# Three id banks in PSUM shared by VectorE and ScalarE, an extra round of distances prepared ahead, and the distance and output buffers folded into other SBUF tensors

A Trainium2 kernel in raw Bass, reviewed for correctness before it was run.

## The reference

~~~python
import numpy as np
import jax
import jax.numpy as jnp
def _softmax(x, axis=-1):
    return jax.nn.softmax(x, axis=axis)
def _gelu(x):
    return jax.nn.gelu(x, approximate=True)
def _silu(x):
    return jax.nn.silu(x)
def _sigmoid(x):
    return jax.nn.sigmoid(x)
def _layernorm(x, axis=-1, eps=1e-05):
    m = jnp.mean(x, axis=axis, keepdims=True)
    v = jnp.var(x, axis=axis, keepdims=True)
    return (x - m) / jnp.sqrt(v + eps)
def _scatter_add(tgt, idx, src, axis=0):
    return tgt.at[idx].add(src)
def _segment_sum(src, seg, n):
    return jax.ops.segment_sum(src, seg, n)
kernel_name = 'mk_dlrm_tower_d1_rec_r8_7f6306'
def setup_inputs(seed: int=0):
    np.random.seed(seed)
    _w = jnp.asarray
    def _rec_inputs():
        import jax
        import jax.numpy as jnp
        _tk = jax.random.key(seed)
        ids = jnp.stack([jax.random.randint(jax.random.fold_in(_tk, 200 + f), (512,), 0, v, jnp.int32) for f, v in enumerate([125000, 1000, 12500, 12500, 12500, 1250, 1000, 12500, 12500, 1250, 12500, 12500, 1250, 12500, 1000, 1250, 1250, 1250, 1000, 1000, 1000, 1000, 1000, 1250, 1250, 1250])], axis=1)
        tbl_0 = 0.05 * jax.random.normal(jax.random.fold_in(_tk, 500 + 0), (125000, 128), jnp.float32)
        tbl_1 = 0.05 * jax.random.normal(jax.random.fold_in(_tk, 500 + 1), (1000, 128), jnp.float32)
        tbl_2 = 0.05 * jax.random.normal(jax.random.fold_in(_tk, 500 + 2), (12500, 128), jnp.float32)
        tbl_3 = 0.05 * jax.random.normal(jax.random.fold_in(_tk, 500 + 3), (12500, 128), jnp.float32)
        tbl_4 = 0.05 * jax.random.normal(jax.random.fold_in(_tk, 500 + 4), (12500, 128), jnp.float32)
        tbl_5 = 0.05 * jax.random.normal(jax.random.fold_in(_tk, 500 + 5), (1250, 128), jnp.float32)
        tbl_6 = 0.05 * jax.random.normal(jax.random.fold_in(_tk, 500 + 6), (1000, 128), jnp.float32)
        tbl_7 = 0.05 * jax.random.normal(jax.random.fold_in(_tk, 500 + 7), (12500, 128), jnp.float32)
        tbl_8 = 0.05 * jax.random.normal(jax.random.fold_in(_tk, 500 + 8), (12500, 128), jnp.float32)
        tbl_9 = 0.05 * jax.random.normal(jax.random.fold_in(_tk, 500 + 9), (1250, 128), jnp.float32)
        tbl_10 = 0.05 * jax.random.normal(jax.random.fold_in(_tk, 500 + 10), (12500, 128), jnp.float32)
        tbl_11 = 0.05 * jax.random.normal(jax.random.fold_in(_tk, 500 + 11), (12500, 128), jnp.float32)
        tbl_12 = 0.05 * jax.random.normal(jax.random.fold_in(_tk, 500 + 12), (1250, 128), jnp.float32)
        tbl_13 = 0.05 * jax.random.normal(jax.random.fold_in(_tk, 500 + 13), (12500, 128), jnp.float32)
        tbl_14 = 0.05 * jax.random.normal(jax.random.fold_in(_tk, 500 + 14), (1000, 128), jnp.float32)
        tbl_15 = 0.05 * jax.random.normal(jax.random.fold_in(_tk, 500 + 15), (1250, 128), jnp.float32)
        tbl_16 = 0.05 * jax.random.normal(jax.random.fold_in(_tk, 500 + 16), (1250, 128), jnp.float32)
        tbl_17 = 0.05 * jax.random.normal(jax.random.fold_in(_tk, 500 + 17), (1250, 128), jnp.float32)
        tbl_18 = 0.05 * jax.random.normal(jax.random.fold_in(_tk, 500 + 18), (1000, 128), jnp.float32)
        tbl_19 = 0.05 * jax.random.normal(jax.random.fold_in(_tk, 500 + 19), (1000, 128), jnp.float32)
        tbl_20 = 0.05 * jax.random.normal(jax.random.fold_in(_tk, 500 + 20), (1000, 128), jnp.float32)
        tbl_21 = 0.05 * jax.random.normal(jax.random.fold_in(_tk, 500 + 21), (1000, 128), jnp.float32)
        tbl_22 = 0.05 * jax.random.normal(jax.random.fold_in(_tk, 500 + 22), (1000, 128), jnp.float32)
        tbl_23 = 0.05 * jax.random.normal(jax.random.fold_in(_tk, 500 + 23), (1250, 128), jnp.float32)
        tbl_24 = 0.05 * jax.random.normal(jax.random.fold_in(_tk, 500 + 24), (1250, 128), jnp.float32)
        tbl_25 = 0.05 * jax.random.normal(jax.random.fold_in(_tk, 500 + 25), (1250, 128), jnp.float32)
        _rk = jax.random.fold_in(_tk, 7)
        r_dense_features = -0.000520686 + 1.00062 * jax.random.normal(jax.random.fold_in(_rk, 101), (512, 128), jnp.float32)
        W_top1 = 0.0405887 * jax.random.normal(jax.random.fold_in(_tk, 801), (607, 512), jnp.float32)
        W_top2 = 0.0441942 * jax.random.normal(jax.random.fold_in(_tk, 802), (512, 256), jnp.float32)
        W_top3 = 0.0625 * jax.random.normal(jax.random.fold_in(_tk, 803), (256, 1), jnp.float32)
        b_top1 = jnp.zeros((512,), jnp.float32)
        b_top2 = jnp.zeros((256,), jnp.float32)
        return (r_dense_features, ids, tbl_0, tbl_1, tbl_2, tbl_3, tbl_4, tbl_5, tbl_6, tbl_7, tbl_8, tbl_9, tbl_10, tbl_11, tbl_12, tbl_13, tbl_14, tbl_15, tbl_16, tbl_17, tbl_18, tbl_19, tbl_20, tbl_21, tbl_22, tbl_23, tbl_24, tbl_25, W_top1, b_top1, W_top2, b_top2, W_top3)
    r_dense_features, ids, tbl_0, tbl_1, tbl_2, tbl_3, tbl_4, tbl_5, tbl_6, tbl_7, tbl_8, tbl_9, tbl_10, tbl_11, tbl_12, tbl_13, tbl_14, tbl_15, tbl_16, tbl_17, tbl_18, tbl_19, tbl_20, tbl_21, tbl_22, tbl_23, tbl_24, tbl_25, W_top1, b_top1, W_top2, b_top2, W_top3 = _rec_inputs()
    def _L0_rec_setup():
        import jax, jax.numpy as jnp
        import numpy as np
        F = 26
        N = F + 1
        _TRIU_I, _TRIU_J = np.triu_indices(N, k=1)
        key = jax.random.key(seed)
        k1, k2 = jax.random.split(key)
        B, D = (2048, 128)
        dense_features = jax.random.normal(k1, (B, D), dtype=jnp.float32)
        sparse_features = jax.random.normal(k2, (B, F, D), dtype=jnp.float32)
        return {'dense_features': dense_features, 'sparse_features': sparse_features}
    _L0_rec_all = _L0_rec_setup()
    _L0_rec_in = {k: v for k, v in _L0_rec_all.items() if k in ()}
    del _L0_rec_all
    return {'r_dense_features': r_dense_features, 'ids': ids, 'tbl_0': tbl_0, 'tbl_1': tbl_1, 'tbl_2': tbl_2, 'tbl_3': tbl_3, 'tbl_4': tbl_4, 'tbl_5': tbl_5, 'tbl_6': tbl_6, 'tbl_7': tbl_7, 'tbl_8': tbl_8, 'tbl_9': tbl_9, 'tbl_10': tbl_10, 'tbl_11': tbl_11, 'tbl_12': tbl_12, 'tbl_13': tbl_13, 'tbl_14': tbl_14, 'tbl_15': tbl_15, 'tbl_16': tbl_16, 'tbl_17': tbl_17, 'tbl_18': tbl_18, 'tbl_19': tbl_19, 'tbl_20': tbl_20, 'tbl_21': tbl_21, 'tbl_22': tbl_22, 'tbl_23': tbl_23, 'tbl_24': tbl_24, 'tbl_25': tbl_25, 'W_top1': W_top1, 'b_top1': b_top1, 'W_top2': W_top2, 'b_top2': b_top2, 'W_top3': W_top3}
def reference(r_dense_features, ids, tbl_0, tbl_1, tbl_2, tbl_3, tbl_4, tbl_5, tbl_6, tbl_7, tbl_8, tbl_9, tbl_10, tbl_11, tbl_12, tbl_13, tbl_14, tbl_15, tbl_16, tbl_17, tbl_18, tbl_19, tbl_20, tbl_21, tbl_22, tbl_23, tbl_24, tbl_25, W_top1, b_top1, W_top2, b_top2, W_top3):
    import jax
    import jax.numpy as jnp
    def _L0_rec_ref(dense_features, sparse_features):
        import jax, jax.numpy as jnp
        import numpy as np
        F = 26
        N = F + 1
        _TRIU_I, _TRIU_J = np.triu_indices(N, k=1)
        combined = jnp.concatenate([dense_features[:, None, :], sparse_features], axis=1)
        interactions = jnp.einsum('bnd,bmd->bnm', combined, combined)
        interactions_flat = interactions[:, _TRIU_I, _TRIU_J]
        return jnp.concatenate([dense_features, interactions_flat], axis=1)
    e = jnp.stack([tbl_0[ids[:, 0]], tbl_1[ids[:, 1]], tbl_2[ids[:, 2]], tbl_3[ids[:, 3]], tbl_4[ids[:, 4]], tbl_5[ids[:, 5]], tbl_6[ids[:, 6]], tbl_7[ids[:, 7]], tbl_8[ids[:, 8]], tbl_9[ids[:, 9]], tbl_10[ids[:, 10]], tbl_11[ids[:, 11]], tbl_12[ids[:, 12]], tbl_13[ids[:, 13]], tbl_14[ids[:, 14]], tbl_15[ids[:, 15]], tbl_16[ids[:, 16]], tbl_17[ids[:, 17]], tbl_18[ids[:, 18]], tbl_19[ids[:, 19]], tbl_20[ids[:, 20]], tbl_21[ids[:, 21]], tbl_22[ids[:, 22]], tbl_23[ids[:, 23]], tbl_24[ids[:, 24]], tbl_25[ids[:, 25]]], axis=1)
    z = _L0_rec_ref(r_dense_features, e)
    z = z.reshape(z.shape[0], -1)
    h = jnp.concatenate([z, r_dense_features], axis=1)
    h = jnp.maximum(h @ W_top1 + b_top1, 0.0)
    h = jnp.maximum(h @ W_top2 + b_top2, 0.0)
    y = h @ W_top3
    return y
_drawn_inputs = setup_inputs
def setup_inputs(seed=0):
    import zlib
    import numpy as np
    out = dict(_drawn_inputs(seed))
    spreads = {'b_top1': (0.0, 0.1), 'b_top2': (0.0, 0.1)}
    factors = {}
    for name, (base, spread) in spreads.items():
        noise = np.random.default_rng([zlib.crc32(name.encode()), seed]).standard_normal(out[name].shape)
        drawn = base * np.exp(spread * noise) if base else spread * noise
        out[name] = jnp.asarray(drawn.astype(out[name].dtype))
    for name, factor in factors.items():
        out[name] = (out[name] * factor).astype(out[name].dtype)
    return out
~~~

## The kernel before

This version passed the check below.

~~~python
from contextlib import ExitStack
import concourse.bass as bass
from concourse import mybir
F32 = mybir.dt.float32
I32 = mybir.dt.int32
U32 = mybir.dt.uint32
F32R = mybir.dt.float32r
ALU = mybir.AluOpType
ACT = mybir.ActivationFunctionType
P = 128
B = 512
D = 128
F = 26
N = F + 1
TILES = B // P
H1, H2 = 512, 256
QUAD = 32
QUADS = P // QUAD
BLOCKS = P // QUADS
CHUNKS = 4
REPEAT = 5
ROWS = N + REPEAT
UNDER = [(0, 11, 5, ROWS), (1, 2, 1, ROWS), (2, 6, 1, ROWS), (3, 22, 1, ROWS)]
OVER = [(0, 1, 5, 7), (1, 12, 1, 15), (2, 17, 1, 21), (3, 7, 1, 10)]
TABLE_ROWS = [125000, 1000, 12500, 12500, 12500, 1250, 1000, 12500, 12500, 1250, 12500, 12500, 1250,
              12500, 1000, 1250, 1250, 1250, 1000, 1000, 1000, 1000, 1000, 1250, 1250, 1250]
LOOKED_UP = 10
TP = 125
SPREAD = 112
by_size = sorted(range(F), key=lambda f: TABLE_ROWS[f])
LOOKUPS = by_size[:LOOKED_UP]
GATHERED = by_size[LOOKED_UP:]
LAST = LOOKED_UP - 1
HALVED = LOOKED_UP - 2
DENSE_SLOT = REPEAT
GATHERED_SLOTS = list(range(DENSE_SLOT + 1, DENSE_SLOT + 1 + len(GATHERED)))
LOOKED_UP_SLOTS = [n for n in range(N) if n != DENSE_SLOT and n not in GATHERED_SLOTS]
SLOT_TABLE = [None] * N
for n, f in list(zip(GATHERED_SLOTS, GATHERED)) + list(zip(LOOKED_UP_SLOTS, LOOKUPS)):
    SLOT_TABLE[n] = f
NBLK = [TABLE_ROWS[f] // TP for f in LOOKUPS]
MAX_BLOCKS = max(NBLK)
SIZES = sorted(set(NBLK))
RAW = 3
PARTS = 2
HOT = 22
BY_SCALAR = 2
PER_COMPARE = 4
FIRST_COMPARE = 2
SUMS = 2
FIRST_HOT = [sum(NBLK[:j]) for j in range(LOOKED_UP)]
BY_VECTOR = [n - BY_SCALAR for n in NBLK]
assert all(TABLE_ROWS[f] % TP == 0 for f in LOOKUPS)
PER_GROUP = 4
GROUPS = [GATHERED_SLOTS[a:a + PER_GROUP] for a in range(0, len(GATHERED), PER_GROUP)]
NG = len(GROUPS)
TURNS = [(t, g) for t in range(TILES) for g in range(NG)]
def runs(slots):
    out = []
    for i, n in enumerate(slots):
        if i and n == slots[i - 1] + 1:
            out[-1][2] = n + 1
        else:
            out.append([i, n, n + 1])
    return out
QUARTERS = H1 // P
WIDE = 2 * QUAD
BANKS = 4
RUN = BLOCKS // BANKS
PAIRS = P // 2
KEEP = 2
AHEAD = 3
WEIGHTS_AFTER = LAST
TURN_AFTER = [1, 2, 3, 4, 5, 6, 7, 8]
LOOK_TURNS = []
for j in range(HALVED):
    LOOK_TURNS += [("look", j)] + [("turn", n) for n, after in enumerate(TURN_AFTER) if after == j]
    if j == 0:
        LOOK_TURNS += [("dense", 0)]
ONE_BANK = 12
VECTOR_TURNS = [1, 3, 5, 7, 8, 9, 10, 11, 12, 13, 14, 15]
TENSOR_STEPS = LOOK_TURNS + [
    ("turn", 7), ("look half", 0), ("turn", 8), ("products", 0), ("look half", 1), ("turn", 9), ("turn", 10),
    ("products", 1), ("turn", 11), ("layer1", 0), ("turn", 12), ("products", 2), ("turn", 13), ("layer2", 0), ("layer1", 1),
    ("turn", 14), ("most of layer1", 2), ("turn", 15), ("rest of layer1", 2), ("products", 3), ("layer2", 1),
    ("layer2", 2), ("last layer1", 3), ("layer3", 0), ("layer3", 1), ("layer3", 2), ("layer2", 3), ("layer3", 3),
]
VECTOR_STEPS = [
    ("turn", 7), ("turn", 8), ("products", 0), ("turn", 9), ("turn", 10), ("weights", 0), ("products", 1),
    ("turn", 11), ("turn", 12), ("products", 2), ("turn", 13), ("turn", 14), ("turn", 15), ("products", 3),
    ("layer3", 0), ("layer3", 1), ("layer3", 2), ("layer2", 3), ("layer3", 3),
]
SCALAR_STEPS = [
    ("products", 0), ("look half", 1), ("products", 1), ("layer1", 0), ("products", 2), ("layer2", 0), ("layer1", 1),
    ("layer1", 2), ("products", 3), ("layer2", 1), ("layer2", 2), ("layer1", 3), ("layer2", 3),
]
def product_rows():
    held = {}
    for k, m, step, rows in UNDER + OVER:
        for c in range(CHUNKS):
            for n in range(rows):
                held[c, QUAD * k + n] = (n if n < N else n - N, m + c * step)
    where, seen = {}, set()
    for at, (n, m) in sorted(held.items()):
        if n != m and (min(n, m), max(n, m)) not in seen:
            seen.add((min(n, m), max(n, m)))
            where[at] = (n, m)
    assert len(seen) == N * (N - 1) // 2
    return where
def dlrm_tower(nc, dense, idx_rows, ids_look, tables, w1, w2, small, out):
    with ExitStack() as ctx:
        def sb(name, shape, dt=F32):
            return ctx.enter_context(nc.sbuf_tensor(name, shape, dt))
        def psum(name, shape):
            return ctx.enter_context(nc.psum_tensor(name, shape, F32))
        def sem(name):
            return ctx.enter_context(nc.semaphore(name))
        idx = sb("idx", [P, TILES, F], I32)
        dense_rows = sb("dense_rows", [P, TILES, D])
        vecs = sb("vecs", [P, KEEP, NG, PER_GROUP, D])
        vecs_t = sb("vecs_t", [P, TILES, PAIRS, ROWS, 2])
        dense_t = sb("dense_t", [P, TILES, P])
        ident = sb("ident", [P, P])
        w1_sb = sb("w1_sb", [P, 2 + CHUNKS, H1])
        w2_sb = sb("w2_sb", [P, H1 // P, H2])
        small_sb = sb("small_sb", [P, 8])
        b1_col, b2_col, w3_col = small_sb[:, 0:4], small_sb[:, 4:6], small_sb[:, 6:8]
        prods = sb("prods", [P, 2, CHUNKS, P])
        h1 = sb("h1", [P, 2, H1 // P, P])
        h2 = sb("h2", [P, TILES, H2 // P, P])
        ids_rows = sb("ids_rows", [LOOKED_UP, B], I32)
        ids_rows_f = sb("ids_rows_f", [LOOKED_UP, B], F32R)
        pick = sb("pick", [LOOKED_UP, LOOKED_UP, P], F32R)
        row_of = sb("row_of", [P, len(SIZES), MAX_BLOCKS])
        table = sb("table", [P, RAW, MAX_BLOCKS, D])
        table_hi = sb("table_hi", [P, PARTS, MAX_BLOCKS, D], F32R)
        table_lo = sb("table_lo", [P, PARTS, MAX_BLOCKS, D], F32R)
        one_hot = sb("one_hot", [P, HOT, B], F32R)
        distance = sb("distance", [P, BY_SCALAR, B])
        one = sb("one", [P, 1])
        warm = sb("warm", [P, 1])
        y_sb = distance[0:1, 0, :]
        bank = psum("bank", [P, 2 * BANKS, 512])
        turned = [bank[:, 2 + i, :].rearrange("p (s r) -> p s r", r=P) for i in range(2)]
        gram_cols = bank[:, BANKS:, 0:2 * N * RUN].rearrange("p k (m b) -> p k m b", b=RUN)
        looked_up = [bank[:, j % SUMS, :] for j in range(LOOKED_UP)]
        ids_for_dve = [bank[:, BANKS + i, :] for i in range(2)]
        ids_for_act = [bank[:, BANKS + 2 + i, :] for i in range(2)]
        h1_banks = [bank[:, i, :].rearrange("p (o r) -> p o r", r=P) for i in (1, BANKS + 2, BANKS + 3, 0)]
        def h1_ps(t, o):
            return h1_banks[o][:, 0, :] if t == TILES - 1 else h1_banks[0 if t % 2 else 3][:, o, :]
        def h2_ps(t, o):
            return turned[1 - o][:, 0, :] if t == TILES - 1 else turned[1][:, o, :]
        y_ps = [bank[0:1, BANKS + i, 0:P] for i in range(2)]
        idx_in = sem("idx_in")
        dense_in = sem("dense_in")
        w_in = sem("w_in")
        row_in = sem("row_in")
        pick_ok = sem("pick_ok")
        row_f_ok = sem("row_f_ok")
        ids_ps_ok = sem("ids_ps_ok")
        dense_ok = sem("dense_ok")
        dense_out = sem("dense_out")
        half_ok = sem("half_ok")
        table_in = [sem(f"table_in{i}") for i in range(RAW)]
        rows_ok = sem("rows_ok")
        hi_ok = sem("hi_ok")
        lo_ok = sem("lo_ok")
        one_ok = sem("one_ok")
        hot_dve = sem("hot_dve")
        hot_act = sem("hot_act")
        distance_ok = sem("distance_ok")
        hot_used = sem("hot_used")
        look_out = sem("look_out")
        gathered = [[sem(f"gathered{t}_{g}") for g in range(NG)] for t in range(TILES)]
        ident_zero = sem("ident_zero")
        ident_ok = sem("ident_ok")
        w_dense_ok = sem("w_dense_ok")
        turned_ok = sem("turned_ok")
        slots_act = sem("slots_act")
        slots_dve = sem("slots_dve")
        gram_ok = sem("gram_ok")
        prods_dve = sem("prods_dve")
        prods_act = sem("prods_act")
        h1_ok = sem("h1_ok")
        h1_out = sem("h1_out")
        h2_ok = sem("h2_ok")
        h2_out = sem("h2_out")
        h2_dve = sem("h2_dve")
        y_ok = sem("y_ok")
        y_out = sem("y_out")
        stored = sem("stored")
        BY_ENGINE = (QUADS // 2) * (len(UNDER) + len(OVER))
        def looked(j):
            return FIRST_HOT[j] + NBLK[j]
        def pieces(n):
            return len(runs(GROUPS[n % NG]))
        def bank_of_turn(n):
            return n % 2 if n < ONE_BANK else 0
        def outs(by_vector, n):
            return sum(pieces(i) for i in range(n + 1) if (i in VECTOR_TURNS) == by_vector)
        def turn_is_out(engine, n):
            if n in VECTOR_TURNS:
                engine.wait_ge(slots_dve, outs(True, n))
            else:
                engine.wait_ge(slots_act, outs(False, n))
        def tile_is_out(engine, t):
            n = NG * (t + 1) - 1
            engine.wait_ge(slots_dve, outs(True, n))
            engine.wait_ge(slots_act, outs(False, n))
            engine.wait_ge(dense_out, 2)
        def load_table(engine, j):
            f = LOOKUPS[j]
            rows = tables[f].rearrange("(p c) d -> p c d", p=TP)
            if j >= RAW:
                engine.wait_ge(lo_ok, j - RAW + 1)
            for a, b in [(0, SPREAD), (SPREAD, TP)]:
                engine.dma_start(table[a:b, j % RAW, 0:NBLK[j], :], rows[a:b]).then_inc(table_in[j % RAW], 16)
        def copy_slots(engine, copy, done, n):
            t, g = TURNS[n]
            engine.wait_ge(turned_ok, n + 1)
            slots = GROUPS[g]
            src = turned[bank_of_turn(n)].rearrange("d s (r x) -> d s r x", x=2)
            for i, a, b in runs(slots):
                copy(vecs_t[:, t, :, a:b, :].rearrange("d r s x -> d s r x"), src[:, i:i + b - a]).then_inc(done, 1)
        def copy_products(engine, copy, done, t, quads):
            engine.wait_ge(gram_ok, t + 1)
            if t >= 2:
                engine.wait_ge(h1_ok, QUARTERS * (t - 1))
            def move(q, k, m, step, rows):
                g, x = q // 2, q % 2
                m += x * N
                at = WIDE * x + QUAD * g
                src = gram_cols[QUAD * q:QUAD * q + rows, :, m:m + (CHUNKS - 1) * step + 1:step, :]
                dst = prods[QUAD * k:QUAD * k + rows, t % 2, :, at:at + QUAD]
                return copy(dst.rearrange("p c (k b) -> p c k b", k=BANKS), src.rearrange("p k c b -> p c k b"))
            for q in quads:
                for part in UNDER:
                    move(q, *part).then_inc(done, 1)
            for i, q in enumerate(quads):
                for n, part in enumerate(OVER):
                    engine.wait_ge(done, BY_ENGINE * t + len(UNDER) * i + n + 1)
                    move(q, *part).then_inc(done, 1)
        block = ctx.enter_context(nc.Block())
        @block.sync
        def _(sp):
            sp.dma_start(idx[:], idx_rows).then_inc(idx_in, 16)
            load_table(sp, 0)
            load_table(sp, 1)
            sp.dma_start(dense_rows[:], dense).then_inc(dense_in, 16)
            load_table(sp, 2)
            for j in range(3, LOOKED_UP):
                load_table(sp, j)
                if j == WEIGHTS_AFTER:
                    sp.dma_start(w1_sb[:], w1).then_inc(w_in, 16)
                    sp.dma_start(w2_sb[:], w2).then_inc(w_in, 16)
                    sp.dma_start(small_sb[:], small).then_inc(w_in, 16)
            sp.wait_ge(y_out, TILES)
            sp.dma_start(out.rearrange("b o -> o b"), y_sb).then_inc(stored, 16)
            sp.wait_ge(stored, 16)
        @block.gpsimd
        def _(pool):
            def gather(t, g):
                n = NG * t + g
                if n > AHEAD:
                    pool.wait_ge(turned_ok, n - AHEAD)
                for i, s in enumerate(GROUPS[g]):
                    f = SLOT_TABLE[s]
                    nc.gpsimd.indirect_dma_start(
                        out=vecs[:, t % KEEP, g, i, :], out_offset=None, in_=tables[f],
                        in_offset=bass.IndirectOffsetOnAxis(
                            ap=idx[:, t, f:f + 1].bitcast(U32), axis=0),
                    ).then_inc(gathered[t][g], 16)
            nc.gpsimd.memset(ident[:], 0.0).then_inc(ident_zero, 1)
            pool.wait_ge(ident_zero, 1)
            nc.gpsimd.affine_select(out=ident[:], in_=ident[:], compare_op=ALU.not_equal, fill=1.0, base=0,
                                    pattern=[[-1, P]], channel_multiplier=1).then_inc(ident_ok, 1)
            for i, nb in enumerate(SIZES):
                nc.gpsimd.iota(row_of[:, i, 0:nb], pattern=[[1, nb]], base=0, channel_multiplier=nb,
                               allow_small_or_imprecise_dtypes=True).then_inc(rows_ok, 1)
            pool.wait_ge(idx_in, 16)
            for t, g in TURNS:
                gather(t, g)
        @block.tensor
        def _(pe):
            def pairs_copied(t):
                pe.wait_ge(prods_dve, BY_ENGINE * (t + 1))
                pe.wait_ge(prods_act, BY_ENGINE * (t + 1))
            def quarter1_dense(t, o):
                nc.tensor.matmul(h1_ps(t, o), w1_sb[:, 0, o * P:(o + 1) * P], dense_t[:, t, :], start=True, stop=False)
            def quarter1_pairs(t, o):
                for c in range(CHUNKS):
                    mm = nc.tensor.matmul(h1_ps(t, o), w1_sb[:, 2 + c, o * P:(o + 1) * P], prods[:, t % 2, c, :],
                                          start=False, stop=(c == CHUNKS - 1))
                mm.then_inc(h1_ok, 1)
            def mlp1(t, quarters):
                for o in quarters:
                    if o == 0:
                        pairs_copied(t)
                        if t == 0:
                            pe.wait_ge(w_in, 48)
                            pe.wait_ge(w_dense_ok, 1)
                            pe.wait_ge(look_out, LOOKED_UP + SUMS)
                        else:
                            pe.wait_ge(h1_out, QUARTERS * (t - 1))
                    quarter1_dense(t, o)
                    quarter1_pairs(t, o)
            def mlp1_last():
                t = TILES - 1
                pe.wait_ge(h1_out, QUARTERS * (t - 1))
                quarter1_dense(t, 0)
                pairs_copied(t)
                quarter1_pairs(t, 0)
                for o in range(1, QUARTERS):
                    if o == QUARTERS - 1:
                        pe.wait_ge(h1_out, QUARTERS * t)
                    quarter1_dense(t, o)
                    quarter1_pairs(t, o)
            def mlp2(t):
                if t == 0:
                    turn_is_out(pe, ONE_BANK - 1)
                else:
                    pe.wait_ge(h2_out, 2 * t)
                if t == TILES - 1:
                    turn_is_out(pe, len(TURNS) - 1)
                order = [(c, o) for c in range(QUARTERS) for o in range(2)] if t == TILES - 1 else \
                    [(c, o) for o in range(2) for c in range(QUARTERS)]
                for c, o in order:
                    if o == 0:
                        pe.wait_ge(h1_out, QUARTERS * t + c + 1)
                    mm = nc.tensor.matmul(h2_ps(t, o), w2_sb[:, c, o * P:(o + 1) * P], h1[:, t % 2, c, :],
                                          start=(c == 0), stop=(c == QUARTERS - 1))
                    if c == QUARTERS - 1:
                        mm.then_inc(h2_ok, 1)
            def mlp3(t):
                if t == 0:
                    pe.wait_ge(prods_dve, BY_ENGINE * TILES)
                    pe.wait_ge(prods_act, BY_ENGINE * TILES)
                if t >= 2:
                    pe.wait_ge(y_out, t - 1)
                if t == TILES - 1:
                    pe.wait_ge(h2_dve, 1)
                    pe.wait_ge(h2_out, 2 * t + 1)
                else:
                    pe.wait_ge(h2_out, 2 * t + 2)
                for c in range(H2 // P):
                    mm = nc.tensor.matmul(y_ps[t % 2], w3_col[:, c:c + 1], h2[:, t, c, :],
                                          start=(c == 0), stop=(c == H2 // P - 1))
                mm.then_inc(y_ok, 1)
            def turn_dense():
                pe.wait_ge(ident_ok, 1)
                pe.wait_ge(dense_in, 16)
                for t in range(TILES):
                    mm = nc.tensor.transpose(turned[1][:, t, :], dense_rows[:, t, :], ident[:])
                mm.then_inc(dense_ok, 1)
            def turn(n):
                t, g = TURNS[n]
                pe.wait_ge(gathered[t][g], 16 * PER_GROUP)
                if n == 1:
                    pe.wait_ge(dense_out, 2)
                if n >= 2:
                    turn_is_out(pe, n - 1 if n > ONE_BANK else n - 2)
                for i in range(PER_GROUP):
                    mm = nc.tensor.transpose(turned[bank_of_turn(n)][:, i, :], vecs[:, t % KEEP, g, i, :], ident[:])
                mm.then_inc(turned_ok, 1)
            def spread_ids(j):
                if j == 0:
                    pe.wait_ge(pick_ok, 1)
                    pe.wait_ge(row_f_ok, 1)
                if j >= 2:
                    pe.wait_ge(hot_dve, sum(BY_VECTOR[:j - 1]))
                    pe.wait_ge(distance_ok, BY_SCALAR * (j - 1))
                for ids in (ids_for_dve[j % 2], ids_for_act[j % 2]):
                    nc.tensor.matmul(ids, pick[:, j, :], ids_rows_f[:], start=True, stop=True).then_inc(ids_ps_ok, 1)
            def look_up(j):
                if j >= SUMS:
                    pe.wait_ge(look_out, j - SUMS + 1)
                pe.wait_ge(hi_ok, j + 1)
                for c in range(NBLK[j]):
                    k = FIRST_HOT[j] + c
                    if c < BY_VECTOR[j]:
                        pe.wait_ge(hot_dve, sum(BY_VECTOR[:j]) + c + 1)
                    else:
                        pe.wait_ge(hot_act, BY_SCALAR * j + c - BY_VECTOR[j] + 1)
                    nc.tensor.matmul(looked_up[j], table_hi[0:TP, j % PARTS, c, :], one_hot[0:TP, k % HOT, :],
                                     start=(c == 0), stop=False)
                if j + 2 < LOOKED_UP:
                    spread_ids(j + 2)
                pe.wait_ge(lo_ok, j + 1)
                for c in range(NBLK[j]):
                    k = FIRST_HOT[j] + c
                    nc.tensor.matmul(looked_up[j], table_lo[0:TP, j % PARTS, c, :], one_hot[0:TP, k % HOT, :],
                                     start=False, stop=(c == NBLK[j] - 1)).then_inc(hot_used, 1)
            def look_up_half(j, h):
                samples = slice(B // 2 * h, B // 2 * (h + 1))
                sums = looked_up[j][:, 0:B // 2]
                pe.wait_ge(look_out, j - SUMS + 1 + h * SUMS)
                if h == 0:
                    pe.wait_ge(hi_ok, j + 1)
                for c in range(NBLK[j]):
                    k = FIRST_HOT[j] + c
                    if h == 0 and c < BY_VECTOR[j]:
                        pe.wait_ge(hot_dve, sum(BY_VECTOR[:j]) + c + 1)
                    elif h == 0:
                        pe.wait_ge(hot_act, BY_SCALAR * j + c - BY_VECTOR[j] + 1)
                    nc.tensor.matmul(sums, table_hi[0:TP, j % PARTS, c, :],
                                     one_hot[0:TP, k % HOT, samples], start=(c == 0), stop=False)
                if h == 0:
                    pe.wait_ge(lo_ok, j + 1)
                for c in range(NBLK[j]):
                    k = FIRST_HOT[j] + c
                    mm = nc.tensor.matmul(sums, table_lo[0:TP, j % PARTS, c, :],
                                          one_hot[0:TP, k % HOT, samples], start=False, stop=(c == NBLK[j] - 1))
                mm.then_inc(half_ok, 1)
            def products(t):
                tile_is_out(pe, t)
                pe.wait_ge(look_out, LOOKED_UP + SUMS * (t // 2))
                if t >= 1:
                    pe.wait_ge(prods_dve, BY_ENGINE * t)
                    pe.wait_ge(prods_act, BY_ENGINE * t)
                for b in range(BLOCKS):
                    for g in range(P // WIDE):
                        first = BLOCKS * g + b // 2 * 2
                        both = vecs_t[:, t, first:first + 2, :, b % 2]
                        mm = nc.tensor.matmul(gram_cols[WIDE * g:WIDE * (g + 1), b // RUN, :, b % RUN],
                                              both.rearrange("p x s -> p (x s)"), both[:, :, 0:N],
                                              start=True, stop=True)
                mm.then_inc(gram_ok, 1)
            spread_ids(0)
            spread_ids(1)
            for step, i in TENSOR_STEPS:
                if step == "turn":
                    turn(i)
                elif step == "dense":
                    turn_dense()
                elif step == "look":
                    look_up(i)
                elif step == "look half":
                    for j in range(HALVED, LOOKED_UP):
                        look_up_half(j, i)
                elif step == "products":
                    products(i)
                elif step == "layer1":
                    mlp1(i, range(QUARTERS))
                elif step == "most of layer1":
                    mlp1(i, range(QUARTERS - 1))
                elif step == "rest of layer1":
                    mlp1(i, range(QUARTERS - 1, QUARTERS))
                elif step == "last layer1":
                    mlp1_last()
                elif step == "layer2":
                    mlp2(i)
                else:
                    mlp3(i)
        @block.vector
        def _(dve):
            def copy_y(t):
                dve.wait_ge(y_ok, t + 1)
                y = y_sb[:, t * P:(t + 1) * P].rearrange("o (b x y) -> o x b y", x=2, y=2)
                nc.vector.tensor_copy(y, y_ps[t % 2].rearrange("o (x b y) -> o x b y", x=2, y=2)).then_inc(y_out, 1)
            def last_relu2():
                t, o = TILES - 1, 1
                dve.wait_ge(h2_ok, 2 * t + o + 1)
                nc.vector.tensor_scalar(h2[:, t, o, :], h2_ps(t, o), b2_col[:, o:o + 1], 0.0, ALU.add, ALU.max)\
                    .then_inc(h2_dve, 1)
            def make_one_hot(j):
                dve.wait_ge(ids_ps_ok, 2 * j + 1)
                c = 0
                while c < BY_VECTOR[j]:
                    k = FIRST_HOT[j] + c
                    n = min(PER_COMPARE if j else FIRST_COMPARE, BY_VECTOR[j] - c, HOT - k % HOT)
                    if k + n > HOT:
                        dve.wait_ge(hot_used, k + n - HOT)
                    ids = ids_for_dve[j % 2][0:TP, :].unsqueeze(1)
                    rows = row_of[0:TP, SIZES.index(NBLK[j]), c:c + n].unsqueeze(2)
                    nc.vector.tensor_tensor(one_hot[0:TP, k % HOT:k % HOT + n, :], ids.to_broadcast([TP, n, B]),
                                            rows.to_broadcast([TP, n, B]), ALU.is_equal).then_inc(hot_dve, n)
                    c += n
            def split_table(j):
                dve.wait_ge(hi_ok, j + 1)
                if j >= PARTS:
                    dve.wait_ge(hot_used, looked(j - PARTS))
                nc.vector.tensor_tensor(table_lo[0:TP, j % PARTS, 0:NBLK[j], :], table[0:TP, j % RAW, 0:NBLK[j], :],
                                        table_hi[0:TP, j % PARTS, 0:NBLK[j], :].bitcast(F32),
                                        ALU.subtract).then_inc(lo_ok, 1)
            nc.vector.memset(one[:], 1.0).then_inc(one_ok, 1)
            dve.wait_ge(ident_ok, 1)
            nc.vector.tensor_copy(pick[:], ident[0:LOOKED_UP, 0:LOOKED_UP].unsqueeze(2).to_broadcast(
                [LOOKED_UP, LOOKED_UP, P])).then_inc(pick_ok, 1)
            dve.wait_ge(rows_ok, len(SIZES))
            for j in range(LOOKED_UP):
                make_one_hot(j)
                for n, after in enumerate(TURN_AFTER):
                    if after == j - 2 and n in VECTOR_TURNS:
                        copy_slots(dve, nc.vector.tensor_copy, slots_dve, n)
                split_table(j)
            for step, i in VECTOR_STEPS:
                if step == "turn":
                    copy_slots(dve, nc.vector.tensor_copy, slots_dve, i)
                elif step == "products":
                    copy_products(dve, nc.vector.tensor_copy, prods_dve, i, [0, 1])
                elif step == "weights":
                    dve.wait_ge(w_in, 48)
                    nc.vector.tensor_tensor(w1_sb[:, 0, :], w1_sb[:, 0, :], w1_sb[:, 1, :], ALU.add)\
                        .then_inc(w_dense_ok, 1)
                elif step == "layer2":
                    last_relu2()
                else:
                    copy_y(i)
        @block.scalar
        def _(act):
            def relu1(t):
                if t == 0:
                    act.wait_ge(w_in, 48)
                if t >= 2:
                    act.wait_ge(h2_ok, 2 * (t - 1))
                if t < TILES - 1:
                    act.wait_ge(h1_ok, QUARTERS * (t + 1))
                for o in range(QUARTERS):
                    if t == TILES - 1:
                        act.wait_ge(h1_ok, QUARTERS * t + o + 1)
                    nc.scalar.activation(h1[:, t % 2, o, :], h1_ps(t, o), ACT.Relu,
                                         bias=b1_col[:, o:o + 1]).then_inc(h1_out, 1)
            def relu2(t):
                halves = 1 if t == TILES - 1 else 2
                act.wait_ge(h2_ok, 2 * t + halves)
                for o in range(halves):
                    nc.scalar.activation(h2[:, t, o, :], h2_ps(t, o), ACT.Relu,
                                         bias=b2_col[:, o:o + 1]).then_inc(h2_out, 1)
            def table_hi_part(j):
                act.wait_ge(table_in[j % RAW], 32 * (j // RAW + 1))
                if j >= PARTS:
                    act.wait_ge(hot_used, looked(j - PARTS))
                nc.scalar.copy(table_hi[0:TP, j % PARTS, 0:NBLK[j], :], table[0:TP, j % RAW, 0:NBLK[j], :])\
                    .then_inc(hi_ok, 1)
            def move_sums(j, tiles, sums):
                s = LOOKED_UP_SLOTS[j]
                again = s + N if s < REPEAT else s
                slots = vecs_t[:, tiles, :, s:again + 1:N, :].rearrange("p t r s x -> p s (t r) x")
                sums = sums.rearrange("p (s r x) -> p s r x", s=1, x=2)
                nc.scalar.copy(slots, sums.to_broadcast(slots.shape)).then_inc(look_out, 1)
            def slots_of_lookup(j):
                act.wait_ge(hot_used, looked(j))
                move_sums(j, slice(0, TILES), looked_up[j])
            def slots_of_half(j, h):
                act.wait_ge(half_ok, SUMS * h + j - HALVED + 1)
                move_sums(j, slice(TILES // 2 * h, TILES // 2 * (h + 1)), looked_up[j][:, 0:B // 2])
            def copy_dense():
                act.wait_ge(dense_ok, 1)
                slot = vecs_t[:, :, :, DENSE_SLOT:DENSE_SLOT + 1, :].rearrange("p t r s x -> p s (t r) x")
                nc.scalar.copy(slot, turned[1].rearrange("p t (r s x) -> p s (t r) x", s=1, x=2)).then_inc(dense_out, 1)
                nc.scalar.copy(dense_t[:].rearrange("d t (x b y) -> d t x b y", x=2, y=2),
                               turned[1].rearrange("d t (b x y) -> d t x b y", x=2, y=2)).then_inc(dense_out, 1)
            def make_one_hot_blocks(j):
                if j == 0:
                    act.wait_ge(rows_ok, len(SIZES))
                act.wait_ge(ids_ps_ok, 2 * j + 2)
                for i in range(BY_SCALAR):
                    c = BY_VECTOR[j] + i
                    if j:
                        act.wait_ge(hot_act, BY_SCALAR * (j - 1) + i + 1)
                    at = row_of[0:TP, SIZES.index(NBLK[j]), c:c + 1]
                    nc.scalar.activation(distance[0:TP, i, :], ids_for_act[j % 2][0:TP, :], ACT.Square, bias=at,
                                         scale=-1.0).then_inc(distance_ok, 1)
                for i in range(BY_SCALAR):
                    k = FIRST_HOT[j] + BY_VECTOR[j] + i
                    act.wait_ge(distance_ok, BY_SCALAR * j + i + 1)
                    if k >= HOT:
                        act.wait_ge(hot_used, k - HOT + 1)
                    nc.scalar.activation(one_hot[0:TP, k % HOT, :], distance[0:TP, i, :], ACT.Relu, bias=one[0:TP],
                                         scale=-1.0).then_inc(hot_act, 1)
            act.dma_start(ids_rows[:], ids_look).then_inc(row_in, 16)
            act.wait_ge(one_ok, 1)
            nc.scalar.activation(warm[:], one[:], ACT.Relu)
            act.wait_ge(row_in, 16)
            nc.scalar.copy(ids_rows_f[:], ids_rows[:]).then_inc(row_f_ok, 1)
            for j in range(PARTS):
                table_hi_part(j)
                make_one_hot_blocks(j)
            for j in range(LOOKED_UP):
                if j < HALVED:
                    slots_of_lookup(j)
                else:
                    slots_of_half(j, 0)
                if j + PARTS < LOOKED_UP:
                    table_hi_part(j + PARTS)
                    make_one_hot_blocks(j + PARTS)
                if j == 0:
                    copy_dense()
                for n, after in enumerate(TURN_AFTER):
                    if after == j and n not in VECTOR_TURNS:
                        copy_slots(act, nc.scalar.copy, slots_act, n)
            for step, t in SCALAR_STEPS:
                if step == "look half":
                    for j in range(HALVED, LOOKED_UP):
                        slots_of_half(j, t)
                elif step == "products":
                    copy_products(act, nc.scalar.copy, prods_act, t, [2, 3])
                elif step == "layer1":
                    relu1(t)
                else:
                    relu2(t)
def kernel(**inputs):
    import numpy as np
    import concourse.bacc as bacc
    from concourse.bass_utils import run_bass_kernel_spmd
    nc = bacc.Bacc("TRN2", target_bir_lowering=False, num_devices=1)
    arrays = {}
    def given(name, a):
        a = np.ascontiguousarray(a)
        arrays[name] = a
        return nc.dram_tensor(name, a.shape, mybir.dt.from_np(a.dtype), kind="ExternalInput").ap()
    w = np.asarray(inputs["W_top1"])
    w1 = np.zeros((P, 2 + CHUNKS, H1), w.dtype)
    w1[:, 0] = w[0:D]
    w1[:, 1] = w[w.shape[0] - D:]
    number = {}
    for n in range(N):
        for m in range(n + 1, N):
            number[n, m] = len(number)
    feature = [0 if n == DENSE_SLOT else 1 + SLOT_TABLE[n] for n in range(N)]
    for (c, p), pair in product_rows().items():
        w1[p, 2 + c] = w[D + number[tuple(sorted(feature[s] for s in pair))]]
    w2 = np.asarray(inputs["W_top2"]).reshape(H1 // P, P, H2).transpose(1, 0, 2)
    cols = [np.asarray(inputs[k]).reshape(-1, P).T for k in ("b_top1", "b_top2", "W_top3")]
    ids = np.asarray(inputs["ids"])
    dense = given("dense", np.asarray(inputs["r_dense_features"]).reshape(TILES, P, D).transpose(1, 0, 2))
    idx_rows = given("idx_rows", ids.reshape(TILES, P, F).transpose(1, 0, 2))
    ids_look = given("ids_look", ids.T[LOOKUPS].reshape(LOOKED_UP, B))
    tables = [given(f"tbl_{f}", inputs[f"tbl_{f}"]) for f in range(F)]
    w1 = given("w1", w1)
    w2 = given("w2", w2)
    small = given("small", np.concatenate(cols, axis=1))
    out = nc.dram_tensor("y", (B, 1), F32, kind="ExternalOutput").ap()
    dlrm_tower(nc, dense, idx_rows, ids_look, tables, w1, w2, small, out)
    r = run_bass_kernel_spmd(nc, [arrays], core_ids=[0])
    return r.results[0]["y"]
~~~

## The change

The change lets ScalarE compute the squared distances for its one-hot blocks one lookup earlier, so the tensor engine waits less for the last blocks of each table. The spread ids of a lookup now go into one PSUM bank that both engines read, three banks rotating, instead of one bank per engine. The first lookup keeps a separate bank for ScalarE so that both engines can start together. To pay for two rounds of distances, they live in the memory later used by `prods` and `h1`, and the output row moves into a retired slot of `table`.

~~~diff
--- before.py
+++ after.py
@@ -47,8 +47,9 @@
 BY_SCALAR = 2
 PER_COMPARE = 4
 FIRST_COMPARE = 2
 SUMS = 2
+IDS = 3
 FIRST_HOT = [sum(NBLK[:j]) for j in range(LOOKED_UP)]
 BY_VECTOR = [n - BY_SCALAR for n in NBLK]
 assert all(TABLE_ROWS[f] % TP == 0 for f in LOOKUPS)
 PER_GROUP = 4
@@ -124,10 +125,12 @@
         w1_sb = sb("w1_sb", [P, 2 + CHUNKS, H1])
         w2_sb = sb("w2_sb", [P, H1 // P, H2])
         small_sb = sb("small_sb", [P, 8])
         b1_col, b2_col, w3_col = small_sb[:, 0:4], small_sb[:, 4:6], small_sb[:, 6:8]
-        prods = sb("prods", [P, 2, CHUNKS, P])
-        h1 = sb("h1", [P, 2, H1 // P, P])
+        shared = sb("shared", [P, 2, 2, B])
+        prods = shared[:, 0].rearrange("p t (c r) -> p t c r", r=P)
+        h1 = shared[:, 1].rearrange("p t (c r) -> p t c r", r=P)
+        distance = [shared[:, i] for i in range(2)]
         h2 = sb("h2", [P, TILES, H2 // P, P])
         ids_rows = sb("ids_rows", [LOOKED_UP, B], I32)
         ids_rows_f = sb("ids_rows_f", [LOOKED_UP, B], F32R)
         pick = sb("pick", [LOOKED_UP, LOOKED_UP, P], F32R)
@@ -135,18 +138,17 @@
         table = sb("table", [P, RAW, MAX_BLOCKS, D])
         table_hi = sb("table_hi", [P, PARTS, MAX_BLOCKS, D], F32R)
         table_lo = sb("table_lo", [P, PARTS, MAX_BLOCKS, D], F32R)
         one_hot = sb("one_hot", [P, HOT, B], F32R)
-        distance = sb("distance", [P, BY_SCALAR, B])
         one = sb("one", [P, 1])
         warm = sb("warm", [P, 1])
-        y_sb = distance[0:1, 0, :]
+        y_sb = table[0:1, 0, 0:TILES, :].rearrange("p t d -> p (t d)")
         bank = psum("bank", [P, 2 * BANKS, 512])
         turned = [bank[:, 2 + i, :].rearrange("p (s r) -> p s r", r=P) for i in range(2)]
         gram_cols = bank[:, BANKS:, 0:2 * N * RUN].rearrange("p k (m b) -> p k m b", b=RUN)
         looked_up = [bank[:, j % SUMS, :] for j in range(LOOKED_UP)]
-        ids_for_dve = [bank[:, BANKS + i, :] for i in range(2)]
-        ids_for_act = [bank[:, BANKS + 2 + i, :] for i in range(2)]
+        ids_ps = [bank[:, BANKS + i, :] for i in range(IDS)]
+        first_ids_for_act = bank[:, BANKS + IDS, :]
         h1_banks = [bank[:, i, :].rearrange("p (o r) -> p o r", r=P) for i in (1, BANKS + 2, BANKS + 3, 0)]
         def h1_ps(t, o):
             return h1_banks[o][:, 0, :] if t == TILES - 1 else h1_banks[0 if t % 2 else 3][:, o, :]
         def h2_ps(t, o):
@@ -362,17 +364,23 @@
                     turn_is_out(pe, n - 1 if n > ONE_BANK else n - 2)
                 for i in range(PER_GROUP):
                     mm = nc.tensor.transpose(turned[bank_of_turn(n)][:, i, :], vecs[:, t % KEEP, g, i, :], ident[:])
                 mm.then_inc(turned_ok, 1)
-            def spread_ids(j):
+            def spread_ids(j, to):
+                nc.tensor.matmul(to, pick[:, j, :], ids_rows_f[:], start=True, stop=True).then_inc(ids_ps_ok, 1)
+            def spread_first_ids():
+                pe.wait_ge(pick_ok, 1)
+                pe.wait_ge(row_f_ok, 1)
+                spread_ids(0, ids_ps[0])
+                spread_ids(0, first_ids_for_act)
+                spread_ids(1, ids_ps[1])
+            def spread_next_ids(j):
                 if j == 0:
-                    pe.wait_ge(pick_ok, 1)
-                    pe.wait_ge(row_f_ok, 1)
-                if j >= 2:
-                    pe.wait_ge(hot_dve, sum(BY_VECTOR[:j - 1]))
-                    pe.wait_ge(distance_ok, BY_SCALAR * (j - 1))
-                for ids in (ids_for_dve[j % 2], ids_for_act[j % 2]):
-                    nc.tensor.matmul(ids, pick[:, j, :], ids_rows_f[:], start=True, stop=True).then_inc(ids_ps_ok, 1)
+                    spread_ids(2, ids_ps[2])
+                if j + IDS < LOOKED_UP:
+                    pe.wait_ge(hot_dve, sum(BY_VECTOR[:j + 1]))
+                    pe.wait_ge(distance_ok, BY_SCALAR * (j + 1))
+                    spread_ids(j + IDS, ids_ps[j % IDS])
             def look_up(j):
                 if j >= SUMS:
                     pe.wait_ge(look_out, j - SUMS + 1)
                 pe.wait_ge(hi_ok, j + 1)
@@ -383,10 +391,9 @@
                     else:
                         pe.wait_ge(hot_act, BY_SCALAR * j + c - BY_VECTOR[j] + 1)
                     nc.tensor.matmul(looked_up[j], table_hi[0:TP, j % PARTS, c, :], one_hot[0:TP, k % HOT, :],
                                      start=(c == 0), stop=False)
-                if j + 2 < LOOKED_UP:
-                    spread_ids(j + 2)
+                spread_next_ids(j)
                 pe.wait_ge(lo_ok, j + 1)
                 for c in range(NBLK[j]):
                     k = FIRST_HOT[j] + c
                     nc.tensor.matmul(looked_up[j], table_lo[0:TP, j % PARTS, c, :], one_hot[0:TP, k % HOT, :],
@@ -425,10 +432,9 @@
                         mm = nc.tensor.matmul(gram_cols[WIDE * g:WIDE * (g + 1), b // RUN, :, b % RUN],
                                               both.rearrange("p x s -> p (x s)"), both[:, :, 0:N],
                                               start=True, stop=True)
                 mm.then_inc(gram_ok, 1)
-            spread_ids(0)
-            spread_ids(1)
+            spread_first_ids()
             for step, i in TENSOR_STEPS:
                 if step == "turn":
                     turn(i)
                 elif step == "dense":
@@ -463,16 +469,18 @@
                 dve.wait_ge(h2_ok, 2 * t + o + 1)
                 nc.vector.tensor_scalar(h2[:, t, o, :], h2_ps(t, o), b2_col[:, o:o + 1], 0.0, ALU.add, ALU.max)\
                     .then_inc(h2_dve, 1)
             def make_one_hot(j):
-                dve.wait_ge(ids_ps_ok, 2 * j + 1)
+                dve.wait_ge(ids_ps_ok, j + 2 if j else 1)
+                if j:
+                    dve.wait_ge(distance_ok, BY_SCALAR * (j + 1))
                 c = 0
                 while c < BY_VECTOR[j]:
                     k = FIRST_HOT[j] + c
                     n = min(PER_COMPARE if j else FIRST_COMPARE, BY_VECTOR[j] - c, HOT - k % HOT)
                     if k + n > HOT:
                         dve.wait_ge(hot_used, k + n - HOT)
-                    ids = ids_for_dve[j % 2][0:TP, :].unsqueeze(1)
+                    ids = ids_ps[j % IDS][0:TP, :].unsqueeze(1)
                     rows = row_of[0:TP, SIZES.index(NBLK[j]), c:c + n].unsqueeze(2)
                     nc.vector.tensor_tensor(one_hot[0:TP, k % HOT:k % HOT + n, :], ids.to_broadcast([TP, n, B]),
                                             rows.to_broadcast([TP, n, B]), ALU.is_equal).then_inc(hot_dve, n)
                     c += n
@@ -550,41 +558,49 @@
                 slot = vecs_t[:, :, :, DENSE_SLOT:DENSE_SLOT + 1, :].rearrange("p t r s x -> p s (t r) x")
                 nc.scalar.copy(slot, turned[1].rearrange("p t (r s x) -> p s (t r) x", s=1, x=2)).then_inc(dense_out, 1)
                 nc.scalar.copy(dense_t[:].rearrange("d t (x b y) -> d t x b y", x=2, y=2),
                                turned[1].rearrange("d t (b x y) -> d t x b y", x=2, y=2)).then_inc(dense_out, 1)
-            def make_one_hot_blocks(j):
+            def make_distances(j):
                 if j == 0:
                     act.wait_ge(rows_ok, len(SIZES))
-                act.wait_ge(ids_ps_ok, 2 * j + 2)
+                act.wait_ge(ids_ps_ok, j + 2)
+                ids = ids_ps[j % IDS] if j else first_ids_for_act
                 for i in range(BY_SCALAR):
                     c = BY_VECTOR[j] + i
-                    if j:
-                        act.wait_ge(hot_act, BY_SCALAR * (j - 1) + i + 1)
+                    if j >= 2:
+                        act.wait_ge(hot_act, BY_SCALAR * (j - 2) + i + 1)
                     at = row_of[0:TP, SIZES.index(NBLK[j]), c:c + 1]
-                    nc.scalar.activation(distance[0:TP, i, :], ids_for_act[j % 2][0:TP, :], ACT.Square, bias=at,
+                    nc.scalar.activation(distance[j % 2][0:TP, i, :], ids[0:TP, :], ACT.Square, bias=at,
                                          scale=-1.0).then_inc(distance_ok, 1)
+            def make_one_hot_blocks(j):
                 for i in range(BY_SCALAR):
                     k = FIRST_HOT[j] + BY_VECTOR[j] + i
                     act.wait_ge(distance_ok, BY_SCALAR * j + i + 1)
                     if k >= HOT:
                         act.wait_ge(hot_used, k - HOT + 1)
-                    nc.scalar.activation(one_hot[0:TP, k % HOT, :], distance[0:TP, i, :], ACT.Relu, bias=one[0:TP],
-                                         scale=-1.0).then_inc(hot_act, 1)
+                    nc.scalar.activation(one_hot[0:TP, k % HOT, :], distance[j % 2][0:TP, i, :], ACT.Relu,
+                                         bias=one[0:TP], scale=-1.0).then_inc(hot_act, 1)
             act.dma_start(ids_rows[:], ids_look).then_inc(row_in, 16)
             act.wait_ge(one_ok, 1)
             nc.scalar.activation(warm[:], one[:], ACT.Relu)
             act.wait_ge(row_in, 16)
             nc.scalar.copy(ids_rows_f[:], ids_rows[:]).then_inc(row_f_ok, 1)
-            for j in range(PARTS):
-                table_hi_part(j)
-                make_one_hot_blocks(j)
+            table_hi_part(0)
+            make_distances(0)
+            make_one_hot_blocks(0)
+            make_distances(1)
+            table_hi_part(1)
+            make_distances(2)
+            make_one_hot_blocks(1)
             for j in range(LOOKED_UP):
                 if j < HALVED:
                     slots_of_lookup(j)
                 else:
                     slots_of_half(j, 0)
                 if j + PARTS < LOOKED_UP:
                     table_hi_part(j + PARTS)
+                    if j + IDS < LOOKED_UP:
+                        make_distances(j + IDS)
                     make_one_hot_blocks(j + PARTS)
                 if j == 0:
                     copy_dense()
                 for n, after in enumerate(TURN_AFTER):
~~~

## The check

The check is the build for the chip, then a run in the instruction-level simulator with its race detector on. The run must end, and the outputs must be finite and agree with the reference within bounds. The ways it can end:

A. it passes
B. a data race: two accesses to the same memory (SBUF, PSUM or DRAM) that nothing orders, a PSUM bank conflict among them
C. a semaphore race: a wait that different increments can meet, or an increment or clear that is not ordered with a wait and can change what the wait sees
D. deadlock or hang: instructions wait on each other for ever, whether the build finds the cycle, the simulator stops, or the run times out
E. NaN or inf turns up in an output or on the way
F. wrong values: finite, but they differ from the reference by more than the check allows
G. a read of memory that was never written or still holds another tile's data, or an access out of bounds
H. the build refuses the kernel: no space, an operand or instruction that the hardware rules do not allow, or a check of the builder such as low-precision accumulation
I. the chip stops the program with an error

## The review, before the run

Constants: `NBLK` is eight 8s then two 10s, `BY_VECTOR` eight 6s then two 8s, `FIRST_HOT` 0, 8, …, 64, 74. Full lookups are j = 0..7; 8 and 9 are halved.

**Count of `ids_ps_ok`.** `spread_first_ids` gives 1 (ids 0, bank 4), 2 (ids 0, bank 7), 3 (ids 1, bank 5). `spread_next_ids(0)` gives 4 (ids 2, bank 6) and 5 (ids 3, bank 4). Calls 1..6 give 6..11 for ids 4..9. So ids j ≥ 1 stand at j + 2, as both `j + 2 if j else 1` and `act.wait_ge(ids_ps_ok, j + 2)` ask. The largest wait is 11 and the total is 11. Only PE increments it.

**Shared id bank.** VectorE and ScalarE reading one bank together would collide. For j ≥ 1 VectorE waits `distance_ok, BY_SCALAR * (j + 1)`, so both ScalarE reads have ended. For j = 0 the banks are 4 and 7. PE rewrites bank j % 3 with ids j + 3 only after `hot_dve, sum(BY_VECTOR[:j + 1])` and `distance_ok, BY_SCALAR * (j + 1)`, so both readers are done. `products(0)` takes banks 4 to 7 after half 0, where PE waited for `hot_dve` 64 and `hot_act` 20. The latter implies `distance_ok` 20.

**Order on ScalarE.** This place deserves the least trust: `make_distances(2)` now precedes `make_one_hot_blocks(1)`.
- It needs `ids_ps_ok` 4, which PE issues inside `look_up(0)` after the hi matmuls. Those need `hi_ok` 1, `hot_dve` 6 and `hot_act` 2, all produced before that point without needing blocks of lookup 1.
- In the loop, `make_distances(j + 3)` needs count j + 5, issued before the lo matmuls that raise `hot_used` to `looked(j)`. ScalarE has already waited for that value.
- VectorE's new wait for distances of j depends on ScalarE's trip j - 3, hence on `look_up(j - 3)`. ScalarE's preceding turn copy (turn j - 5, when even) needs PE only through `look_up(j - 4)`. No cycle appears.
- Distances of 9 are made in trip 6 and blocks of 9 in trip 7. `distance_ok` and `hot_act` both end at 20. The largest `hot_used` waits are 64, which the eight full lookups reach.

**Distance slots.** `distance[j % 2]` is rewritten for j after `hot_act, BY_SCALAR * (j - 2) + i + 1`, exactly the Relu that last read that row. The Relu waits for its own `distance_ok`. Lookups 0 and 1 write fresh memory.

**Distance over `prods` and `h1`.** The first `prods` writes on both engines wait for `gram_ok` 1. PE raises it after `("look half", 0)`, hence after `hot_act` 20, so every distance read is over. `h1` is first written after `h1_ok` 4, later still. UNDER rows are 32 in all four quadrants, and both engines' quads cover every column, so no distance data survives into layer 1.

**`y_sb` over `table` slot 0.** The last load there is j = 9. ScalarE reads it after `table_in[0]` reaches 128, and VectorE reads it for `lo_ok` 10. PE waits for `lo_ok` 10 in half 0, well before `y_ok`, so `copy_y` comes after every reader and after the DMA. The four 128-float rows are contiguous, so the merge to [1, 512] is valid. The store waits for `y_out` 4.

**Views and space.** `shared` is [P, 2, 2, 512], 8 KiB per partition, equal to the old `prods` plus `h1`. Splitting 512 into 4 by 128 gives the old strides, and every use slices the view as before. SBUF use falls by the old 4 KiB distance buffer.

**One-hot ring.** Blocks on ScalarE wait `hot_used, k - HOT + 1`. For trip j that is 8j + 1 + i in the eight-block tables, already passed. VectorE's ring waits are unchanged; for j = 4 they are 14 and 16, met by `look_up(1)`.

**Numerics.** The ids, comparisons, Square and Relu are the same operations on the same values. Bank (j + 3) % 3 equals j % 3, so each reader sees its own ids.

Chances: A 0.91, B 0.03, C 0.01, D 0.02, E 0.005, F 0.01, G 0.005, H 0.01, I 0.00.

Forecast: A.

## The result

The version passed the check.

## An earlier try

An earlier version of this change deadlocked:

~~~text
DeadlockException: Deadlock detected!
simulate(): machine quiescent with 13 timeline(s) still parked — deadlock:
  core 0 I-1202: parked on SemWait { wait: SyncWait { sync_type: semaphore, id: 106, ant_name: Some("ids_ps_ok"), wait_mode: sem_ge_imm, wait_value: Some(1), wait_reg: None }, receive_overhead_ns: 11 }
  core 0 I-1429: parked on SemWait { wait: SyncWait { sync_type: semaphore, id: 103, ant_name: Some("row_in"), wait_mode: sem_ge_imm, wait_value: Some(16), wait_reg: None }, receive_overhead_ns: 8 }
  core 0 I-1431: parked on DeviceAcquire { device: Engine { engine: Activation, component: WAIT_STAGE }, role: OTHER, parts: DeviceParts { mask: 65535, mode: 0 } }
  core 0 I-1433: parked on DeviceAcquire { device: Engine { engine: Activation, component: WAIT_STAGE }, role: OTHER, parts: DeviceParts { mask: 65535, mode: 0 } }
  core 0 I-147: parked on SemWait { wait: SyncWait { sync_type: semaphore, id: 141, ant_name: Some("turned_ok"), wait_mode: sem_ge_imm, wait_value: Some(1), wait_reg: None }, receive_overhead_ns: 8 }
  core 0 I-305: parked on DeviceAcquire { device: Engine { engine: PE, component: WAIT_STAGE }, role: OTHER, parts: DeviceParts { mask: 65535, mode: 0 } }
[cut]
~~~

From that version to this one:

~~~diff
--- before.py
+++ after.py
@@ -579,6 +579,7 @@
                         act.wait_ge(hot_used, k - HOT + 1)
                     nc.scalar.activation(one_hot[0:TP, k % HOT, :], distance[j % 2][0:TP, i, :], ACT.Relu,
                                          bias=one[0:TP], scale=-1.0).then_inc(hot_act, 1)
+            act.dma_start(ids_rows[:], ids_look).then_inc(row_in, 16)
             act.wait_ge(one_ok, 1)
             nc.scalar.activation(warm[:], one[:], ACT.Relu)
             act.wait_ge(row_in, 16)
~~~

## Why

The version passed. One earlier try is shown, and it differs by a single line: `act.dma_start(ids_rows[:], ids_look).then_inc(row_in, 16)` was missing. All the new banks, distance slots and waits were already in it.

**What the earlier try shows.** In code order ScalarE passes `act.wait_ge(row_in, 16)`, then the copy into `ids_rows_f` raises `row_f_ok`. PE's `spread_first_ids` waits for `row_f_ok` before its first matmul raises `ids_ps_ok`. VectorE's `make_one_hot(0)` waits for that count. Without the load nothing raises `row_in`, so this is a missing producer rather than a cycle. The log agrees: `row_in` is parked at 16 and `ids_ps_ok` at 1. Only `make_one_hot(0)` asks for 1, because ScalarE asks for `j + 2`. Of the two places that wait for `turned_ok` 1, ScalarE's copy of turn 0 lies beyond its `row_in` wait. That leaves Pool's gather for n = 4, whose count PE raises only after lookups 0 and 1. With the line restored, the run ended.

**One id bank, two readers.** For j ≥ 1 VectorE runs `dve.wait_ge(distance_ok, BY_SCALAR * (j + 1))`, so ScalarE has finished reading. Lookup 0 uses banks 4 and 7. Without the wait, both engines could read one bank and quadrant at once, which the Trainium skill's "PSUM — Partial Sum Buffer" counts as a collision (not run).

**Reuse of an id bank.** PE's two waits in `spread_next_ids` come before ids j + 3 go into `ids_ps[j % IDS]`. The hi matmuls of `look_up(j)` have already waited for the same `hot_dve` count. They have also waited for `hot_act` 2(j + 1), which comes after those distances. The two waits therefore repeat an existing order.

**Count of `ids_ps_ok`.** Three increments at the start, two in `look_up(0)` and one in each of `look_up(1)` to `look_up(6)` make 11. Ids j ≥ 1 stand at j + 2, and the last wait is 11. Keeping the old `2 * j + 2` would ask for 20 at j = 9, a count that the 11 increments never reach (not run).

**Distances ahead of blocks.** ScalarE puts `make_distances(2)` before `make_one_hot_blocks(1)`. It needs count 4, which PE issues in `look_up(0)`. PE first needs blocks of lookup 1 in `look_up(1)`, later in its order. If ids 2 and 3 were both issued after the hi matmuls of `look_up(1)`, PE would wait for `hot_act` 3 while ScalarE stood earlier, at count 4: a deadlock (not run). If ids 2 alone were moved there, ids 3 would raise count 4 in `look_up(0)` and ScalarE could read bank 6 before ids 2 are in it (not run).

**Two distance slots.** The wait `hot_act, BY_SCALAR * (j - 2) + i + 1` names the Relu that last read the row. In trip j the blocks of j + 1 are already issued when distances j + 3 overwrite the rows those blocks read, so with this wait ScalarE never waits for its own later work.

**Shared memory.** `prods` is first written after `gram_ok` 1. PE raises that after `("look half", 0)`, which needs `hot_act` 20, so all distances have been read. `h1` waits for `h1_ok` 4, later still. `y_sb` lies in table slot 0, last loaded for j = 9. VectorE's `split_table(9)` waits for `hi_ok` 10, and `copy_y` comes after it on the same engine and behind `y_ok`.

**Not settled.** No run removes any one new wait, so which of them are needed is argued from code. The log is cut, so PE's own semaphore wait is not seen. No timing is shown.

## On a chip

No run on a chip is shown. Two readers now share each id bank for lookups 1 to 9, and the Trainium skill's "PSUM — Partial Sum Buffer" says that colliding reads can return wrong data on silicon; the code rules the overlap out only through the `distance_ok` wait. How closely the float32r matmuls and the Square and Relu results on silicon match the simulator is open; no run shown bears on it.

## The review in hindsight

The forecast A was right. The deciding step was to count `ids_ps_ok` as it is now raised (1, 2, 3, then 4 and 5 inside `look_up(0)`, up to 11) and to place each wait in that sequence. That closed the risk in the order `make_distances(2)` before `make_one_hot_blocks(1)`, of which the review rightly said "This place deserves the least trust".

The ownership of the shared bank was closed by the `distance_ok` wait on VectorE, and the aliasing of `prods`, `h1` and `y_sb` by following each first write back to the last read.

Two small gaps remain. The review credits bank reuse to the waits in `spread_next_ids`, which is correct, but does not add that the hi matmuls before them already impose the same order. It also does not mention the head of the chain: `row_f_ok` and `row_in` do not appear in it, and it does not state that `ids_rows` is still loaded. In the version reviewed the load is there, as a context line of the diff. The earlier try lacked just that line, and a check that every wait has a producer would have caught it.

## What to carry to other kernels

When a prologue is rewritten, check that every semaphore waited for still has an instruction that raises it; one lost load parked ScalarE, PE, VectorE and Pool here. When the spacing of increments changes, list the counts in issue order and place each wait in the list. When two engines come to read one PSUM bank, look for a wait that keeps their reads apart, because reads collide with reads. When work is moved ahead in one engine's order, find where the other engine issues its input and check that this comes before anything that needs the postponed work.
